# Two transformer layers: causal attention with MLP, then attention with MoE

A Trainium2 kernel in raw Bass, and a series of changes to it. Each change is traced through the code, then its result is given.

Each layer projects Q, K and V in four chunks of 512 tokens, stores them in DRAM, runs attention over 16 units that take turns in four load slots, and adds the output projection to `x_sb`. Layer 0 then runs an MLP whose weights are decoded from codes in 12 pieces, some beside the projection and the rest beside the first MLP chunk. Layer 1 routes tokens to six of 64 experts, scatters rows to sorted slots, runs the expert tiles through six-slot rings, and gathers the weighted results. Each engine that a block uses has its own program there, and semaphore counts per chunk, unit, tile or slot order the loads, matmuls, PSUM evacuations, masks and stores.

## The inputs

The reference program's inputs, by name, type and shape:

~~~text
L0_attn_X: float32 [4, 512, 256]
L0_attn_ln_g: float32 [256]
L0_attn_ln_b: float32 [256]
L0_attn_Wq: float32 [256, 256]
L0_attn_bq: float32 [256]
L0_attn_Wk: float32 [256, 256]
L0_attn_bk: float32 [256]
L0_attn_Wv: float32 [256, 256]
L0_attn_bv: float32 [256]
L0_attn_Wo: float32 [256, 256]
L0_attn_bo: float32 [256]
L0_ffn_gate_W_packed: int32 [2048, 128]
L0_ffn_gate_scales: float32 [2048, 8]
L0_ffn_up_W_packed: int32 [2048, 128]
L0_ffn_up_scales: float32 [2048, 8]
L0_ffn_down_W_packed: int32 [256, 1024]
L0_ffn_down_scales: float32 [256, 64]
L1_attn_Wq: float32 [256, 256]
L1_attn_bq: float32 [256]
L1_attn_Wk: float32 [256, 256]
L1_attn_bk: float32 [256]
L1_attn_Wv: float32 [256, 256]
L1_attn_bv: float32 [256]
L1_attn_Wo: float32 [256, 256]
L1_attn_bo: float32 [256]
L1_ffn_gate_w: float32 [64, 256]
L1_ffn_w_gate_up: float32 [64, 352, 256]
L1_ffn_w_down: float32 [64, 256, 176]
L1_ffn_ws_gate_up: float32 [704, 256]
L1_ffn_ws_down: float32 [256, 352]
~~~

## The kernel

This version passes the check below. Parts that the changes do not touch are left out, as marked.

~~~python
from contextlib import ExitStack
import numpy as np
import concourse.bass as bass
from concourse import mybir
F32 = mybir.dt.float32
F32R = mybir.dt.float32r
BF16 = mybir.dt.bfloat16
I32 = mybir.dt.int32
U32 = mybir.dt.uint32
ALU = mybir.AluOpType
ACT = mybir.ActivationFunctionType
AX_X = mybir.AxisListType.X
P = 128
D = 256
T = 2048
S = 512
B = T // S
CT = 4
CHUNK = CT * P
NCH = T // CHUNK
KD = D // P
NTT = T // P
LN_EPS = 1e-5
NEG = -1e30
class Scope:
    def __init__(self, nc, ctx, tag):
        self.nc, self.ctx, self.tag = nc, ctx, tag
    def sbuf(self, name, shape, dt=F32):
        return self.ctx.enter_context(self.nc.sbuf_tensor(f"{self.tag}_{name}", shape, dt))
    def psum(self, name, shape, dt=F32):
        return self.ctx.enter_context(self.nc.psum_tensor(f"{self.tag}_{name}", shape, dt))
    def sem(self, name):
        return self.ctx.enter_context(self.nc.semaphore(f"{self.tag}_{name}"))
def make_constants(nc, x_dram, x_sb, ident, ident_bf, mask_q):
    with ExitStack() as ctx:
# ... lines 36 to 39 left out
        def _(sp):
            for c in range(NCH):
                sp.dma_start(x_sb[:, c * CT:(c + 1) * CT, :],
                             x_dram[c].rearrange("(i p) d -> p i d", p=P)).then_inc(x_loaded, 16)
            sp.wait_ge(x_loaded, 16 * NCH)
        @block.gpsimd
        def _(pool):
            for t in (ident, ident_bf, mask_q):
                pool.memset(t[:, :], 0.0).then_inc(filled, 1)
            pool.wait_ge(filled, 3)
            for t in (ident, ident_bf):
                pool.affine_select(out=t[:, :], in_=t[:, :], compare_op=ALU.not_equal, fill=1.0, base=0,
                                   pattern=[[-1, P]], channel_multiplier=1).then_inc(shaped, 1)
            pool.affine_select(out=mask_q[:, :], in_=mask_q[:, :], compare_op=ALU.is_ge, fill=NEG, base=0,
                               pattern=[[-1, P]], channel_multiplier=1).then_inc(shaped, 1)
            pool.wait_ge(shaped, 3)
def wait(eng, sem, n):
    if not isinstance(n, int) or n > 0:
        eng.wait_ge(sem, n)
def chunks(eng, body):
    body(0, True)
    with eng.Fori(1, NCH - 1) as c:
        body(c, True)
    body(NCH - 1, False)
class NormStats:
# ... lines 65 to 77 left out
    def on_vector(self, dve, tile, turn=0):
# ... lines 79 to 95 left out
        dve.drain()
    def on_scalar(self, act, turn=0):
        act.wait_ge(self.inv_done, turn + 1)
        act.activation(self.root[:, :], self.inv[:, :], ACT.Sqrt).then_inc(self.root_done, 1)
def token_tile(x, n):
    return x[:, bass.ds(n, 1), :].rearrange("p o d -> p (o d)")
def project_qkv(nc, tag, x_sb, ident, w, affine, q_dram, k_dram, v_dram, heads, pitch):
    hd = D // heads
    with ExitStack() as ctx:
# ... lines 105 to 137 left out
        NQ = 2 * KD
        @block.sync
        def _(sp):
# ... lines 141 to 149 left out
            def body(c, more):
                for j, dst in enumerate((q_dram, k_dram)):
                    sp.wait_ge(lo_done, c * NQ + (j + 1) * KD)
                    for part, t in enumerate((hi, lo)):
                        sp.dma_start(dst[part].rearrange("(k p) t -> p k t", p=P)[:, :, bass.ds(c * CHUNK, CHUNK)],
                                     t[:, j, :, :].bitcast(F32)).then_inc(qk_stored, 16)
                sp.wait_ge(v_written, c * 2 + 2)
                sp.dma_start(v_dram.rearrange("(i p) f -> p i f", p=P)[:, bass.ds(c * CT, CT), :],
                             vs[:, :, :]).then_inc(v_stored, 16)
            chunks(sp, body)
            sp.wait_ge(qk_stored, 16 * 4 * NCH)
            sp.wait_ge(v_stored, 16 * NCH)
        @block.gpsimd
        def _(pool):
            pool.memset(vs[:, :, :], 0.0).then_inc(v_columns_set, 1)
            pool.wait_ge(v_columns_set, 1)
            for i in range(CT):
                pool.memset(v4[:, i, :, hd:hd + 1], 1.0).then_inc(v_columns_set, 1)
        @block.vector
        def _(dve):
            def norm(c):
                ns.on_vector(dve, lambda i: token_tile(x_sb, c * CT + i), c)
                if affine:
# ... lines 173 to 176 left out
                    ns2.on_vector(dve, lambda i: xo[:, i, :], c)
                    wait(dve, affine_loaded, 32 if isinstance(c, int) and c == 0 else 0)
                    for i in range(CT):
                        dve.scalar_tensor_tensor(out=x1[:, i, :], in0=xo[:, i, :], scalar=ns2.mean(i), in1=gb[:, 0, :],
# ... lines 181 to 191 left out
            def body(c, more):
                if more:
                    norm(c + 1)
                wait(dve, qk_stored, c * 64)
                for n in range(NQ):
                    j, m = n // KD, n % KD
                    dve.wait_ge(hi_done, c * NQ + n + 1)
                    dve.scalar_tensor_tensor(out=lo[:, j, m, :], in0=ps_qk[:, n, :], scalar=bqk[:, j, m:m + 1],
                                             in1=hi[:, j, m, :], op0=ALU.add, op1=ALU.subtract).then_inc(lo_done, 1)
                wait(dve, v_stored, c * 16)
                for b in range(2):
                    dve.wait_ge(v_done, c * 2 + b + 1)
                    dve.tensor_tensor(v4[:, 2 * b:2 * b + 2, :, 0:hd],
                                      ps_v[:, b, :, :].rearrange("p i (h c) -> p i h c", c=hd),
                                      bv[:, :].rearrange("p (h c) -> p h c", c=hd).unsqueeze(1)
                                      .to_broadcast([P, 2, heads, hd]), ALU.add).then_inc(v_written, 1)
# ... lines 208 to 222 left out
            def body(c, more):
                if more:
                    roots(c + 1)
                wait(act, qk_stored, c * 64)
                for n in range(NQ):
                    j, m = n // KD, n % KD
                    act.wait_ge(qk_done, c * NQ + n + 1)
                    act.activation(hi[:, j, m, :], ps_qk[:, n, :], ACT.Identity,
                                   bias=bqk[:, j, m:m + 1]).then_inc(hi_done, 1)
                if more:
                    copy_xt(c + 1)
# ... lines 234 to 246 left out
            def body(c, more):
                pe.wait_ge(xt_ready, c + 1)
                for n in range(NQ):
                    j, m = n // KD, n % KD
                    wait(pe, lo_done, (c - 1) * NQ + n + 1)
                    for k in range(KD):
                        ins = pe.matmul(ps_qk[:, n, :], wt[j][:, k, m * P:(m + 1) * P], xt[:, k, :],
                                        start=k == 0, stop=k == KD - 1)
                    ins.then_inc(qk_done, 1)
                for b in range(2):
                    wait(pe, v_written, (c - 1) * 2 + b + 1)
                    for i in range(2):
                        for k in range(KD):
                            ins = pe.matmul(ps_v[:, b, i, :], xt[:, k, (2 * b + i) * P:(2 * b + i + 1) * P],
                                            wt[2][:, k, :], start=k == 0, stop=k == KD - 1)
                    ins.then_inc(v_done, 1)
                if more:
                    turn(c + 1)
# ... lines 265 to 268 left out
UNITS = 16
UF = 64
SLOTS = 4
NEG_ROW = 96
# ... lines 273 to 279 left out
    def plus(self, d):
        return Unit(self.t, self.c + d)
    def exists(self):
        return not isinstance(self.n, int) or 0 <= self.n < UNITS
def attention(nc, tag, ident, ident_bf, mask_q, q_dram, k_dram, v_dram, att_dram,
# ... lines 285 to 292 left out
    with ExitStack() as ctx:
# ... lines 294 to 302 left out
        rsum = s.sbuf("rsum", [P, CT, hu, 1])
        att = s.sbuf("att", [P, CT, UF])
        ps_1 = s.psum("ps_1", [P, 2, S])
        ps_2 = s.psum("ps_2", [P, 2, 2, S])
        ps_o = s.psum("ps_o", [rows, S])
        ps_tr = s.psum("ps_tr", [P, S])
        q_zeroed = s.sem("q_zeroed")
        k_zeroed = s.sem("k_zeroed")
        k_stacks_set = s.sem("k_stacks_set")
        qk_loaded = [s.sem(f"qk_loaded{z}") for z in range(SLOTS)]
        v_loaded = [s.sem(f"v_loaded{z}") for z in range(SLOTS)]
        neg_loaded = [s.sem(f"neg_loaded{z}") for z in range(SLOTS)]
        s1_done = s.sem("s1_done")
        max_done = s.sem("max_done")
        neg_ready = s.sem("neg_ready")
        neg_turned = s.sem("neg_turned")
        neg_copied = s.sem("neg_copied")
        s2_done = s.sem("s2_done")
        exp_done = s.sem("exp_done")
        exp_seen = s.sem("exp_seen")
        masked = s.sem("masked")
# ... lines 324 to 328 left out
        block = ctx.enter_context(nc.Block())
        def loop(eng, body):
            for u in range(-1, SLOTS):
                body(Unit(0, u))
            with eng.Fori(1, UNITS // SLOTS - 1) as t:
                for c in range(SLOTS):
                    body(Unit(t, c))
            for u in range(UNITS - SLOTS, UNITS + 2):
                body(Unit(0, u))
# ... lines 338 to 345 left out
        ng = sum(len(g) for g in groups)
        def group(step, n):
            return sum(len(g) for g in groups[:step]) + n
        def last_exp(j):
            return ((j + 1) * hu - 1) // 2 + 1
        @block.sync
        def _(sp):
            def load(u):
                z = u.slot
                if not u.plus(-SLOTS).exists():
                    sp.wait_ge(q_zeroed, z + 1)
                    sp.wait_ge(k_stacks_set, z + 1)
                b, g = u.n // 4, u.n % 4
                for a, both in enumerate(parts):
                    for dram, stack, blocks in ((q_dram, qs, both[0]), (k_dram, ks, both[1])):
                        for row, half in blocks:
                            src = dram[half][bass.ds(g * UF, UF), bass.ds(b * S, S)]
                            sp.dma_start(stack[a][z][row:row + hd, :, :].bitcast(F32),
                                         src.rearrange("(h d) t -> d h t", d=hd)).then_inc(qk_loaded[z], 16)
            def load_v(u):
# ... lines 366 to 376 left out
            def store_output(u):
                if not u.exists():
                    return
                b, g = u.n // 4, u.n % 4
                sp.wait_ge(normalized, u.n + 1)
                dst = att_dram[bass.ds(b * S, S), bass.ds(g * UF, UF)]
                sp.dma_start(dst.rearrange("(i p) f -> p i f", p=P), att[:, :, :]).then_inc(att_stored, 16)
            def body(u):
                w = u.plus(2)
                if w.exists():
                    if u.plus(-2).exists():
                        sp.wait_ge(s2_done, (u.n - 1) * nx)
                    load(w)
                    if u.plus(-2).exists():
                        sp.wait_ge(pv_done, (u.n - 1) * CT)
                    load_v(w)
                load_maxima(u)
                store_output(u.plus(-2))
            load(Unit(0, 0))
            load_v(Unit(0, 0))
            loop(sp, body)
            sp.wait_ge(att_stored, 16 * UNITS)
        @block.gpsimd
        def _(pool):
            for z in range(SLOTS):
                pool.memset(qs[last_part][z][64:P, :, :].bitcast(F32), 0.0).then_inc(q_zeroed, 1)
            pool.wait_ge(q_zeroed, SLOTS)
            def mask(u):
                if not u.exists():
                    return
                for n in range(nx):
                    pool.wait_ge(exp_done, u.n * nx + n + 1)
                    pool.sem_inc(exp_seen, 1)
                    diagonal = pt[:, 2 * n:2 * n + 2, 0:P]
                    pool.affine_select(out=diagonal, in_=diagonal, compare_op=ALU.is_ge, fill=0.0, base=0,
                                       pattern=[[0, 2], [1, P]], channel_multiplier=-1).then_inc(masked, 1)
            if causal:
                loop(pool, lambda u: mask(u.plus(-1)))
        @block.tensor
        def _(pe):
            def scores_q(u, step, part):
                if not u.exists():
                    return
                i = S1_ORDER[step]
                z = u.slot
                if step == 0 and part == 0:
                    pe.wait_ge(qk_loaded[z], (u.turn + 1) * 16 * n_loads)
                of_step = len(groups[step])
                for n in range((part * of_step + 1) // 2, ((part + 1) * of_step + 1) // 2):
                    g = group(step, n)
                    wait(pe, max_done, u.n * ng + g - 1)
                    bank = (u.c * ng + g) % 2
                    for a_h, h in enumerate(groups[step][n]):
                        out = ps_1[:, bank, a_h * width(i):(a_h + 1) * width(i)]
                        for a in range(len(parts)):
                            rows_a = NEG_ROW if a == last_part else P
                            ins = pe.matmul(out, qs[a][z][0:rows_a, h, i * P:(i + 1) * P],
                                            ks[a][z][0:rows_a, h, 0:width(i)],
# ... lines 435 to 438 left out
                    ins.then_inc(s1_done, 1)
            def scores_k(u, j, part):
                if not u.exists():
                    return
# ... lines 443 to 445 left out
                for n in [n for n in range(nx) if 2 * n // hu == j][part:part + 1]:
                    wait(pe, exp_done, u.n * nx + n - 1)
                    for e in (2 * n, 2 * n + 1):
                        jj, h = e // hu, e % hu
                        out = ps_2[:, n % 2, e % 2, 0:S - off(jj)]
                        for a in range(len(parts)):
                            ins = pe.matmul(out, ks[a][z][:, h, jj * P:(jj + 1) * P], qs[a][z][:, h, off(jj):S],
                                            start=a == 0, stop=a == last_part)
                    ins.then_inc(s2_done, 1)
            def values(u, j):
                if not u.exists():
                    return
                z = u.slot
                if j == 0:
                    pe.wait_ge(v_loaded[z], (u.turn + 1) * 16)
                    wait(pe, o_copied, u.n)
                pe.wait_ge(masked if causal else exp_done, u.n * nx + last_exp(j))
                for h in range(hu):
                    ins = pe.matmul(ps_o[h * pitch:(h + 1) * pitch, off(j):S], vs[z][:, j, h * pitch:(h + 1) * pitch],
                                    pt[:, j * hu + h, 0:S - off(j)], start=j == 0, stop=j == CT - 1)
                ins.then_inc(pv_done, 1)
            def turn_output(u):
                if not u.exists():
                    return
                pe.wait_ge(o_copied, u.n + 1)
                wait(pe, normalized, u.n)
                w = u.plus(2)
                if w.exists():
                    pe.wait_ge(neg_copied, w.n + 1)
                for i in range(CT):
                    ins = pe.transpose(ps_tr[:, i * rows:(i + 1) * rows], osb[:, i * P:(i + 1) * P],
                                       ident[0:rows, 0:rows])
                ins.then_inc(o_turned, 1)
            def turn_maxima(u):
                if not u.exists():
                    return
                pe.wait_ge(neg_ready, u.n + 1)
                wait(pe, normalized, u.n - 2)
                pe.transpose(ps_tr[0:2 * nt, 0:P], neg[:, :, :].bitcast(F32).rearrange("p r n -> p (r n)"),
                             ident[:, :]).then_inc(neg_turned, 1)
            def quarter(u, step, w, j, between):
                scores_q(u, step, 0)
                scores_k(w, j, 0)
                for f in between:
                    f()
                scores_q(u, step, 1)
                scores_k(w, j, 1)
            def body(u):
                v, w = u.plus(-1), u.plus(1)
                quarter(u, 3, v, 0, [lambda: values(u.plus(-2), 2)])
                quarter(w, 0, v, 1, [lambda: values(u.plus(-2), 3)])
                quarter(w, 1, v, 2, [lambda: turn_maxima(u), lambda: values(v, 0)])
                quarter(w, 2, v, 3, [lambda: turn_output(u.plus(-2)), lambda: values(v, 1)])
            loop(pe, body)
        @block.scalar
        def _(act):
            def exps(u, j, parts=(0, 1)):
                if not u.exists():
                    return
                for n in [n for n in range(nx) if 2 * n // hu == j][parts[0]:parts[-1] + 1]:
                    act.wait_ge(s2_done, u.n * nx + n + 1)
                    wait(act, pv_done, (u.n - 1) * CT + (2 * n + 1) // hu + 1)
                    w = S - off(j)
                    act.activation(pt[:, 2 * n:2 * n + 2, 0:w], ps_2[:, n % 2, :, 0:w], ACT.Exp,
                                   scale=scale).then_inc(exp_done, 1)
            def copy_output(u):
                if not u.exists():
# ... lines 513 to 521 left out
                if w.exists():
                    act.wait_ge(neg_loaded[w.slot], (w.turn + 1) * 32)
                act.activation(neg_t[:, :], ps_tr[0:2 * nt, 0:P], ACT.Copy).then_inc(neg_copied, 1)
            def body(u):
                v = u.plus(-1)
                exps(v, 0)
                exps(v, 1)
                copy_output(u.plus(-2))
                copy_maxima(u)
                exps(v, 2)
                exps(v, 3)
            loop(act, body)
        @block.vector
        def _(dve):
            def maxima(u, step):
                if not u.exists():
                    return
                i = S1_ORDER[step]
                for n, hs in enumerate(groups[step]):
                    g = group(step, n)
                    dve.wait_ge(s1_done, u.n * ng + g + 1)
                    dve.tensor_reduce(mx[:, hs[0]:hs[-1] + 1, i], ps_1[:, (u.c * ng + g) % 2, 0:len(hs) * width(i)]
                                      .rearrange("p (h w) -> p h w", h=len(hs)), AX_X, ALU.max).then_inc(max_done, 1)
            def split_maxima(u):
                if not u.exists():
# ... lines 547 to 554 left out
            def normalize(u):
# ... lines 556 to 562 left out
                dve.tensor_tensor(att[:, :, :].rearrange("p i (h c) -> p i h c", c=hd), out[:, :, :, 0:hd],
                                  rsum[:, :, :, :].to_broadcast([P, CT, hu, hd]), ALU.mult).then_inc(normalized, 1)
            def body(u):
                maxima(u, 3)
                split_maxima(u)
                for step in range(3):
                    maxima(u.plus(1), step)
                normalize(u.plus(-2))
            for z in range(SLOTS):
                dve.memset(ks[last_part][z][64:P, :, :].bitcast(F32), 0.0).then_inc(k_zeroed, 1)
                dve.wait_ge(k_zeroed, z + 1)
                dve.memset(ks[last_part][z][NEG_ROW:NEG_ROW + 2, :, :].bitcast(F32), 1.0).then_inc(k_stacks_set, 1)
            loop(dve, body)
PARTS_16 = [(((0, 0), (16, 1), (32, 0), (48, 1)), ((0, 0), (16, 0), (32, 1), (48, 1)))]
PARTS_64 = [(((0, 0), (64, 1)), ((0, 0), (64, 0))), (((0, 0),), ((0, 1),))]
def project_out(nc, tag, x_sb, ident, wo, bo, att_dram, decoder=None, n_decoded=0, xn_all=None):
    with ExitStack() as ctx:
        s = Scope(nc, ctx, tag)
        ns = NormStats(s) if xn_all is not None else None
        w = s.sbuf("w", [P, KD, D])
        b = s.sbuf("b", [P, D])
# ... lines 584 to 596 left out
        def _(sp):
            def load(c):
                sp.dma_start(at[c % 2][:, :, :], att_dram[c * CHUNK:(c + 1) * CHUNK, :]
                             .rearrange("(i p) f -> p i f", p=P)).then_inc(loaded[c % 2], 16)
            load(0)
            sp.dma_start(b[:, :], bo.partition_broadcast(P)).then_inc(weights_loaded, 16)
            sp.dma_start(w[:, :, :], wo.rearrange("(k p) n -> p k n", p=P)).then_inc(weights_loaded, 16)
            load(1)
            for n in range(max(NCH - 2, n_decoded)):
                if n < n_decoded:
                    decoder.load(sp, n)
                if n < NCH - 2:
                    sp.wait_ge(turned, n + 1)
                    load(n + 2)
        @block.gpsimd
        def _(pool):
            pool.wait_ge(weights_loaded, 32)
            for i in range(NTT):
                pool.tensor_tensor(x_sb[:, i, :], x_sb[:, i, :], b[:, :], ALU.add).then_inc(biased, 1)
            for n in range(n_decoded):
                decoder.multiply(pool, n)
# ... lines 618 to 640 left out
        def _(act):
            def copy(c):
                act.wait_ge(turned, c + 1)
                wait(act, made, (c - 1) * CT)
                act.activation(att_t[c % 2][:, :, :], ps_t[:, c % 2, :, :], ACT.Copy).then_inc(copied, 1)
            copy(0)
            for n in range(max(NCH - 1, n_decoded)):
                if n + 1 < NCH:
                    copy(n + 1)
                if n < n_decoded:
                    decoder.convert(act, n)
                if ns:
                    ns.on_scalar(act, n)
            if ns:
                ns.on_scalar(act, NCH - 1)
        @block.vector
        def _(dve):
            if decoder:
                decoder.set_table(dve)
            for c in range(NCH):
                if c < n_decoded:
                    decoder.look_up(dve, c)
                for i in range(CT):
                    dve.wait_ge(biased, c * CT + i + 1)
# ... lines 665 to 676 left out
def mlp(nc, tag, x_sb, ident, w_gate, w_up, w_down, sizes, func, xn_all=None, on_sync=None, on_gpsimd=None,
# ... lines 678 to 680 left out
    with ExitStack() as ctx:
# ... lines 682 to 696 left out
        acted = s.sem("acted")
        gated = s.sem("gated")
        made = s.sem("made")
        added = s.sem("added")
        block = ctx.enter_context(nc.Block())
        def decoding(c, m):
            n = n_decoded + m // 2
            return n if decoder and isinstance(c, int) and c == 0 and m % 2 == 0 and n < decoder.n else None
        def await_decoded(c, n):
            if decoder and isinstance(c, int) and c == 0:
                return n
            return 0
        if on_sync:
            block.sync(on_sync)
        if on_gpsimd:
            block.gpsimd(on_gpsimd)
        @block.vector
        def _(dve):
# ... lines 715 to 726 left out
            def body(c, more):
                for m in range(nm):
                    r = sizes[m]
                    n = decoding(c, m)
                    if n is not None:
                        decoder.look_up(dve, n)
                    dve.wait_ge(acted, c * nm + m + 1)
                    if m == 0:
                        wait(dve, made, c * CT)
                    dve.wait_ge(up_done, c * nm + m + 1)
                    dve.tensor_tensor(inner[0:r, m, :], gs[0:r, m % 2, :], ps_u[0:r, m % 2, :], ALU.mult)\
                        .then_inc(gated, 1)
# ... lines 739 to 751 left out
        def _(act):
            def copy_xt(c):
                act.wait_ge(turned, c + 1)
                wait(act, up_done, c * nm)
                act.activation(xt[:, :, :], ps_t[:, :, :], ACT.Copy).then_inc(xt_ready, 1)
            def body(c, more):
                for m in range(nm):
                    r = sizes[m]
                    n = decoding(c, m)
                    if n is not None:
                        decoder.convert(act, n)
                    if ns and more and m == nm - 1:
                        ns.on_scalar(act, c + 1)
                    act.wait_ge(gate_done, c * nm + m + 1)
                    wait(act, gated, c * nm + m - 1)
                    act.activation(gs[0:r, m % 2, :], ps_g[0:r, m % 2, :], func).then_inc(acted, 1)
                if more:
                    copy_xt(c + 1)
            if ns:
                ns.on_scalar(act)
            copy_xt(0)
            chunks(act, body)
        @block.tensor
        def _(pe):
# ... lines 776 to 782 left out
            def body(c, more):
                pe.wait_ge(xt_ready, c + 1)
                for m in range(nm):
                    r = sizes[m]
                    cols = slice(starts[m], starts[m] + r)
                    wait(pe, decoder and decoder.decoded, await_decoded(c, first(m) if first else 0))
                    for w, ps, freed, done in ((w_gate, ps_g, acted, gate_done), (w_up, ps_u, gated, up_done)):
                        wait(pe, freed, c * nm + m - 1)
                        for k in range(KD):
                            ins = pe.matmul(ps[0:r, m % 2, :], w[:, k, cols], xt[:, k, :],
                                            start=k == 0, stop=k == KD - 1)
                        ins.then_inc(done, 1)
                if more:
                    turn(c + 1)
                wait(pe, decoder and decoder.decoded, await_decoded(c, decoder.n if decoder else 0))
                pe.wait_ge(gated, c * nm + nm)
                for i in range(CT):
                    wait(pe, added, c * CT + i - 1)
# ... lines 801 to 807 left out
PIECE = 512
TABLE = 0xC8643210 - (1 << 32)
class Decoder:
# ... lines 811 to 831 left out
    def load(self, sp, n):
        z, (w, cols) = n % 2, self.place(n)
        wait(sp, self.read, n - 1)
        sp.dma_start(self.code[z][:, :], self.codes[w][:, cols]).then_inc(self.loaded[z], 16)
        sp.dma_start(self.scale[z][:, :], self.scales[w][:, cols].unsqueeze(1).to_broadcast([8, 16, PIECE]))\
            .then_inc(self.loaded[z], 16)
# ... lines 838 to 840 left out
    def look_up(self, dve, n):
# ... lines 842 to 855 left out
        dve.drain()
        dve.tensor_scalar(self.mag[z][:, :, :], self.found[:, :, :], 15, None, ALU.bitwise_and).then_inc(self.read, 1)
    def convert(self, act, n):
        z = n % 2
# ... lines 860 to 870 left out
NE = 64
TOP = 6
FE = 176
FEP = FE // 2
FPAD = 96
NTILE = (T * TOP - NE) // P + NE
NSLOT = NTILE * P
TOP_EPS = 1e-20
def route(nc, tag, ident, gate_w, xn_all, weights, chosen, slot, expert_dram, load_shared):
    with ExitStack() as ctx:
# ... lines 881 to 885 left out
        row = s.sbuf("row", [P, NTT, 1])
        row2 = s.sbuf("row2", [P, NTT, 1])
        shifted = s.sbuf("shifted", [P, NTT, NE])
        exps = s.sbuf("exps", [P, NTT, NE])
        scores = s.sbuf("scores", [P, NTT, NE])
        idx = s.sbuf("idx", [P, NTT, 8], U32)
        idxf = s.sbuf("idxf", [P, NTT, 8])
        mask = [s.sbuf(f"mask{z}", [P, NTT, NE]) for z in range(2)]
        mask_bf = s.sbuf("mask_bf", [P, NTT, NE], BF16)
        before = s.sbuf("before", [P, P], BF16)
        ones = s.sbuf("ones", [P, P], BF16)
        count = s.sbuf("count", [P, NE], I32)
        tiles_i = s.sbuf("tiles_i", [P, NE], I32)
        tiles = s.sbuf("tiles", [P, NE])
        incl = [s.sbuf(f"incl{z}", [P, NE]) for z in range(2)]
        start = s.sbuf("start", [P, NE])
        iota_e = s.sbuf("iota_e", [P, NE])
        iota_t = s.sbuf("iota_t", [P, 2])
        passed = s.sbuf("passed", [P, 2, NE])
        owner = s.sbuf("owner", [P, 2, 1])
        owner_i = s.sbuf("owner_i", [P, 2], I32)
        ps_t = s.psum("ps_t", [P, 2, S])
        ps_l = s.psum("ps_l", [P, 2, S])
# ... lines 909 to 926 left out
        def _(sp):
            sp.dma_start(gw[:, :, :], gate_w.rearrange("(p k) n -> p k n", k=KD)).then_inc(gw_loaded, 16)
            n = load_shared(sp, shared_loaded)
            sp.wait_ge(owned, 1)
            sp.dma_start(expert_dram.rearrange("(p j) -> p j", p=P), owner_i[:, :]).then_inc(owner_stored, 16)
            sp.wait_ge(owner_stored, 16)
            sp.wait_ge(shared_loaded, n)
        @block.gpsimd
        def _(pool):
            pool.memset(ones[:, :], 1.0).then_inc(filled, 1)
            pool.wait_ge(filled, 1)
            pool.affine_select(out=before[:, :], in_=ones[:, :], compare_op=ALU.is_gt, fill=0.0, base=0,
                               pattern=[[1, P]], channel_multiplier=-1).then_inc(shaped, 1)
            pool.iota(iota_e[:, :], pattern=[[1, NE]], base=0, channel_multiplier=0,
                      allow_small_or_imprecise_dtypes=True).then_inc(shaped, 1)
            pool.iota(iota_t[:, :], pattern=[[1, 2]], base=0, channel_multiplier=2,
                      allow_small_or_imprecise_dtypes=True).then_inc(shaped, 1)
        @block.scalar
        def _(act):
            for i in range(NTT):
                act.wait_ge(turned, i + 1)
                if i >= 2:
                    act.wait_ge(logits_done, i - 1)
                act.activation(xt[:, i % 2, :, :], ps_t[:, i % 2, 0:KD * P].rearrange("p (k t) -> p k t", k=KD),
                               ACT.Copy).then_inc(xt_ready, 1)
            act.wait_ge(shifted_done, 1)
            act.activation(exps[:, :, :], shifted[:, :, :], ACT.Exp).then_inc(exps_done, 1)
        @block.tensor
        def _(pe):
# ... lines 956 to 984 left out
        def _(dve):
# ... lines 986 to 1046 left out
            dve.drain()
            dve.tensor_scalar(owner_i[:, :], owner[:, :, 0], float(NE - 1), None, ALU.min).then_inc(owned, 1)
            half = NTT // 2
            for b in range(2):
                dve.tensor_tensor(slot[:, b * half:(b + 1) * half, :], ps_pos[:, b, :, :],
                                  start[:, :].unsqueeze(1).to_broadcast([P, half, NE]), ALU.add)
class Scatter:
    def __init__(self, s, xn_all, chosen, slot, slots, sorted_dram):
        self.xn_all, self.chosen, self.slot, self.slots, self.dram = xn_all, chosen, slot, slots, sorted_dram
        self.picked = s.sbuf("picked", [P, TOP, CT, NE])
# ... lines 1057 to 1067 left out
    def send(self, pool):
        for i in range(NTT):
            if i % CT == 0:
                pool.wait_ge(self.slots_ready, i // CT + 1)
            for k in range(TOP):
                pool.indirect_dma_start(out=self.dram[:, :],
                                        out_offset=bass.IndirectOffsetOnAxis(ap=self.slots[:, k, i:i + 1], axis=0),
                                        in_=self.xn_all[:, i, :], in_offset=None).then_inc(self.scattered, 16)
        pool.wait_ge(self.scattered, 16 * TOP * NTT)
ZERO = 2048
class ZeroFill:
# ... lines 1079 to 1084 left out
    def store(self, sp):
# ... lines 1086 to 1088 left out
        for a in starts:
            n = min(ZERO, size - a)
            sp.dma_start(self.flat[:, a:a + n], self.zero[:, 0:n]).then_inc(self.zeroed, 16)
        sp.wait_ge(self.zeroed, 16 * len(starts))
def experts(nc, tag, ident, w1, w2, expert_dram, sorted_dram, out_dram):
    R = 6
    G = 3
    with ExitStack() as ctx:
# ... lines 1097 to 1132 left out
            def plus(self, d):
                return Tile(self.t, self.c + d)
            def exists(self):
                return not isinstance(self.n, int) or 0 <= self.n < NTILE
        TURNS = NTILE // R
        def loop(eng, body):
            for u in range(-2, R):
                body(Tile(0, u))
            with eng.Fori(1, TURNS - 2) as t:
                for c in range(R):
                    body(Tile(t, c))
            for u in range((TURNS - 2) * R, NTILE + 1):
                body(Tile(0, u))
        @block.gpsimd
        def _(pool):
            for z in range(R):
                pool.memset(wd[z][64:FPAD, :, :], 0.0).then_inc(pads_set, 1)
            pool.wait_ge(pads_set, R)
            pool.memset(hid[:, FE:2 * FPAD], 0.0).then_inc(pads_set, 1)
        @block.sync
        def _(sp):
            sp.wait_ge(pads_set, R + 1)
            def load(u, first):
                z, next_group = u.slot, u.plus(1)
                last = u.n - R + 1 if isinstance(u.n, int) else sp.snap(u.n - R + 1)
                e = sp.value_load(cells[z // G][0:1, z % G:z % G + 1], min_val=0, max_val=NE - 1)
                if not first:
                    sp.wait_ge(gu_done, last)
                sp.dma_start(wgu[z][:, :, :], w1[bass.ds(e, 1)].rearrange("o (p k) f -> p (o k) f", k=KD))\
                    .then_inc(wgu_loaded[z], 16)
                if not first:
                    sp.wait_ge(y_done, last)
                if z % G == G - 1 and next_group.exists():
                    sp.wait_ge(cells_loaded[next_group.slot // G], 16 * (next_group.turn + 1))
                sp.dma_start(wd[z][0:FEP, :, :], w2[bass.ds(e, 1)].rearrange("o (p k) d -> p (o k) d", k=2))\
                    .then_inc(wd_loaded[z], 16)
            def load_cells(u):
                sp.dma_start(cells[u.slot // G][:, :], expert_dram[bass.ds(u.n, G)].unsqueeze(0))\
                    .then_inc(cells_loaded[u.slot // G], 16)
            def step(u, first, more=True):
                load(u, first)
                if u.slot % G == G - 1 and more:
                    load_cells(u.plus(R - G + 1))
# ... lines 1176 to 1186 left out
        def _(pe):
# ... lines 1188 to 1214 left out
            def down(u):
# ... lines 1216 to 1221 left out
                for k in range(2):
                    ins = pe.matmul(ps_y[:, u.bank, 0:D], ht[u.c % 2][:, k, :], wd[u.slot][:, k, :], start=k == 0, stop=k == 1)
                ins.then_inc(y_done, 1)
            pe.wait_ge(pads_set, R + 1)
            def body(u):
                gate_up(u.plus(1))
                turn_h(u)
                turn_x(u.plus(2))
                down(u.plus(-1))
            loop(pe, body)
        @block.scalar
        def _(act):
# ... lines 1234 to 1241 left out
            def gate(u):
# ... lines 1243 to 1245 left out
                act.wait_ge(gated, u.n)
                act.activation(gs[:, :], ps_gu[:, u.bank, 0:FE], ACT.Silu).then_inc(acted, 1)
            def store(u):
                if not u.exists():
# ... lines 1250 to 1257 left out
            def body(u):
                copy_x(u.plus(2))
                gate(u.plus(1))
                if u.plus(2).exists():
                    load_x(u.plus(2 + R))
                store(u.plus(-2))
# ... lines 1264 to 1269 left out
        def _(dve):
            def mul(u):
                if not u.exists():
                    return
                dve.wait_ge(acted, u.n + 1)
                dve.wait_ge(h_turned, u.n)
                dve.tensor_tensor(hid[:, 0:FE], gs[:, :], ps_gu[:, u.bank, FE:2 * FE], ALU.mult).then_inc(gated, 1)
            def copy_h(u):
                if not u.exists():
                    return
                dve.wait_ge(h_turned, u.n + 1)
                if u.plus(-2).exists():
                    dve.wait_ge(y_done, u.n - 1)
                dve.tensor_copy(ht[u.c % 2][:, :, :], ps_h[0:FPAD, 0:2 * P].rearrange("p (k t) -> p k t", k=2))\
                    .then_inc(ht_ready, 1)
            def copy_y(u):
                if not u.exists():
                    return
                if u.plus(-R).exists():
                    dve.wait_ge(y_stored[u.slot], 16 * u.turn)
                dve.wait_ge(y_done, u.n + 1)
                dve.tensor_copy(y[u.slot][:, :], ps_y[:, u.bank, 0:D]).then_inc(y_copied, 1)
            def body(u):
                copy_h(u)
                mul(u.plus(1))
                copy_y(u.plus(-1))
            dve.wait_ge(pads_set, R + 1)
            loop(dve, body)
def gather_add(nc, tag, x_sb, weights, slots, out_dram, y_dram):
    R = 6
    with ExitStack() as ctx:
        s = Scope(nc, ctx, tag)
        got = [s.sbuf(f"got{z}", [P, D]) for z in range(R)]
# ... lines 1303 to 1307 left out
        def _(pool):
            for i in range(NTT):
                for k in range(TOP):
                    n = i * TOP + k
                    if n >= R:
                        pool.wait_ge(added, n - R + 1)
                    pool.indirect_dma_start(out=got[n % R][:, :], out_offset=None, in_=out_dram[:, :],
                                            in_offset=bass.IndirectOffsetOnAxis(ap=slots[:, k, i:i + 1], axis=0))\
                        .then_inc(gathered[n % R], 16)
        @block.vector
        def _(dve):
            for i in range(NTT):
                for k in range(TOP):
                    n = i * TOP + k
                    dve.wait_ge(gathered[n % R], 16 * (n // R + 1))
                    if n:
                        dve.wait_ge(added, n)
                    dve.scalar_tensor_tensor(out=x_sb[:, i, :], in0=got[n % R][:, :], scalar=weights[:, i, k:k + 1],
                                             in1=x_sb[:, i, :], op0=ALU.mult, op1=ALU.add).then_inc(added, 1)
        @block.sync
        def _(sp):
            for c in range(NCH):
                sp.wait_ge(added, (c + 1) * CT * TOP)
                sp.dma_start(y_dram[c].rearrange("(i p) d -> p i d", p=P), x_sb[:, c * CT:(c + 1) * CT, :])\
                    .then_inc(stored, 16)
            sp.wait_ge(stored, 16 * NCH)
def moe(nc, ctx, x_sb, xn_all, ident, gate_w, w1, w2, ws_gate_up, ws_down, sorted_dram, y_dram):
    FS = ws_down.shape[0]
    sizes = [P, P, FS - 2 * P]
    s = Scope(nc, ctx, "moe")
    weights = s.sbuf("weights", [P, NTT, TOP])
    slots = s.sbuf("slots", [P, TOP, NTT], U32)
    sgu = s.sbuf("sgu", [P, KD, 2 * FS])
    sd = s.sbuf("sd", [P, len(sizes), D])
    chosen = s.sbuf("chosen", [P, TOP, NTT, NE])
    slot = s.sbuf("slot", [P, NTT, NE])
    scatter = Scatter(s, xn_all, chosen, slot, slots, sorted_dram)
    expert_dram = nc.dram_tensor("tile_expert", [2 * P], I32, kind="Internal").ap()
    out_dram = nc.dram_tensor("y_sorted", [NSLOT, D], F32, kind="Internal").ap()
    def load_shared(sp, loaded):
        sp.dma_start(sgu[:, :, :], ws_gate_up.rearrange("(p k) f -> p k f", k=KD)).then_inc(loaded, 16)
# ... lines 1349 to 1356 left out
MLP = 2048
BLOCK = 32
SCALE_1 = 0.5
def decoded_mlp(nc, x_sb, ident, wo, bo, att_dram, codes, scales, sorted_dram):
    with ExitStack() as ctx:
        s = Scope(nc, ctx, "mlp_w")
        w_gate, w_up, w_down = (s.sbuf(n, [P, KD, MLP]) for n in ("gate", "up", "down"))
        order = [(w, n) for n in range(MLP // PIECE) for w in (0, 1)] + [(2, n) for n in range(MLP // PIECE)]
        decoder = Decoder(s, codes, scales, [w_gate, w_up, w_down], order)
        zeros = ZeroFill(s, sorted_dram)
        beside_projection = 5
        project_out(nc, "out0", x_sb, ident, wo, bo, att_dram, decoder, beside_projection)
        def on_sync(sp):
            for n in range(beside_projection, decoder.n):
                decoder.load(sp, n)
            zeros.store(sp)
        def on_gpsimd(pool):
            zeros.set(pool)
            for n in range(beside_projection, decoder.n):
                decoder.multiply(pool, n)
        mlp(nc, "mlp", x_sb, ident, w_gate, w_up, lambda m: w_down[:, m % 2, m // 2 * D:(m // 2 + 1) * D],
            [P] * (MLP // P), ACT.Gelu_apprx_tanh, on_sync=on_sync, on_gpsimd=on_gpsimd,
            decoder=decoder, n_decoded=beside_projection, first=lambda m: 2 * (m * P // PIECE + 1))
def program(nc, a, y):
    with ExitStack() as ctx:
        s = Scope(nc, ctx, "all")
        x_sb = s.sbuf("x", [P, NTT, D])
        ident = s.sbuf("ident", [P, P])
        ident_bf = s.sbuf("ident_bf", [P, P], BF16)
        mask_q = s.sbuf("mask_q", [P, P], BF16)
        q_dram = nc.dram_tensor("q_parts", [2, D, T], F32, kind="Internal").ap()
        k_dram = nc.dram_tensor("k_parts", [2, D, T], F32, kind="Internal").ap()
        att_dram = nc.dram_tensor("att", [T, D], F32, kind="Internal").ap()
        first_sem = nc.free_semaphores[0]
        sorted_dram = nc.dram_tensor("x_sorted", [NSLOT, D], F32, kind="Internal").ap()
        make_constants(nc, a["L0_attn_X"], x_sb, ident, ident_bf, mask_q)
        for layer, heads, pitch, causal, parts in ((0, 16, 32, True, PARTS_16), (1, 4, 66, False, PARTS_64)):
            w = {n: a[f"L{layer}_attn_{n}"] for n in ("Wq", "bq", "Wk", "bk", "Wv", "bv", "Wo", "bo")}
            affine = (a["L0_attn_ln_g"], a["L0_attn_ln_b"]) if layer == 0 else None
            v_dram = nc.dram_tensor(f"v{layer}", [T, heads * pitch], F32, kind="Internal").ap()
# ... lines 1397 to 1411 left out
def kernel(**inputs):
# ... lines 1413 to 1437 left out
    aps = {n: nc.dram_tensor(n, v.shape, mybir.dt.from_np(v.dtype), kind="ExternalInput").ap()
           for n, v in arrays.items()}
    y = nc.dram_tensor("y", inp["L0_attn_X"].shape, F32, kind="ExternalOutput").ap()
# ... lines 1441 to 1444 left out
~~~

## The check

Each version is built for the chip and then run in the instruction-level simulator with its race detector on. The run must end, and the outputs must be finite and agree with the reference within bounds. A version can fail by a data race (a PSUM bank conflict among them), a semaphore race, a deadlock, NaN or inf, wrong values, a read of memory that it has not written, or a refusal by the build. The simulator fills memory that was never written with NaN and refuses most reads of bytes that still belong to an earlier tile.

## Change 1, to the kernel above

~~~diff
--- before.py
+++ after.py
@@ -459,7 +459,7 @@
                 if j == 0:
                     pe.wait_ge(v_loaded[z], (u.turn + 1) * 16)
                     wait(pe, o_copied, u.n)
-                pe.wait_ge(masked if causal else exp_done, u.n * nx + last_exp(j))
+                pe.wait_ge(exp_done, u.n * nx + last_exp(j))
                 for h in range(hu):
                     ins = pe.matmul(ps_o[h * pitch:(h + 1) * pitch, off(j):S], vs[z][:, j, h * pitch:(h + 1) * pitch],
                                     pt[:, j * hu + h, 0:S - off(j)], start=j == 0, stop=j == CT - 1)
@@ -469,7 +469,7 @@
                     return
                 pe.wait_ge(o_copied, u.n + 1)
                 wait(pe, normalized, u.n)
-                w = u.plus(2)
+                w = u.plus(1)
                 if w.exists():
                     pe.wait_ge(neg_copied, w.n + 1)
                 for i in range(CT):
@@ -480,7 +480,8 @@
                 if not u.exists():
                     return
                 pe.wait_ge(neg_ready, u.n + 1)
-                wait(pe, normalized, u.n - 2)
+                if u.plus(-2).exists():
+                    pe.wait_ge(normalized, u.n - 1)
                 pe.transpose(ps_tr[0:2 * nt, 0:P], neg[:, :, :].bitcast(F32).rearrange("p r n -> p (r n)"),
                              ident[:, :]).then_inc(neg_turned, 1)
             def quarter(u, step, w, j, between):
@@ -492,10 +493,10 @@
                 scores_k(w, j, 1)
             def body(u):
                 v, w = u.plus(-1), u.plus(1)
-                quarter(u, 3, v, 0, [lambda: values(u.plus(-2), 2)])
-                quarter(w, 0, v, 1, [lambda: values(u.plus(-2), 3)])
-                quarter(w, 1, v, 2, [lambda: turn_maxima(u), lambda: values(v, 0)])
-                quarter(w, 2, v, 3, [lambda: turn_output(u.plus(-2)), lambda: values(v, 1)])
+                quarter(u, 3, v, 0, [lambda: values(u.plus(-2), 3)])
+                quarter(w, 0, v, 1, [lambda: values(v, 0), lambda: turn_output(u.plus(-2))])
+                quarter(w, 1, v, 2, [lambda: turn_maxima(u), lambda: values(v, 1)])
+                quarter(w, 2, v, 3, [lambda: values(v, 2)])
             loop(pe, body)
         @block.scalar
         def _(act):
~~~

The change makes `values` wait on `exp_done` in both layers, alters the waits in `turn_output` and `turn_maxima`, and reorders the `quarter` calls. Two things are to be checked: whether every `pt` diagonal block is masked before `values` reads it in the causal layer, and whether the `o_copied` awaited in `turn_output` can be reached without scores that the Tensor engine issues later.

In the causal layer `hd` is 16, so a unit has `hu` = 4 heads. For each `n`, `exps` writes two `pt` blocks and bumps `exp_done`. `mask` awaits that same count, `u.n * nx + n + 1`, and only then rewrites `pt[:, 2 * n:2 * n + 2, 0:P]` and bumps `masked`. For unit 0, `values` at `j` = 0 now awaits `exp_done` of `last_exp(0)`, 3 // 2 + 1 = 2, and reads blocks 0 to 3 from column 0. Count 1 releases the mask of `n` = 0, count 2 releases the mask of `n` = 1 and the matmuls alike, and no wait joins the Tensor engine to these writes of GpSimd. This is a data race, and on a chip unmasked exponentials could enter the sums.

The second place breaks too. `turn_output(u.plus(-2))` now stands before `scores_k(v, 1, 1)`, while the Scalar body runs both parts of `exps(v, 1)` before `copy_output(u.plus(-2))`. The awaited copy therefore needs scores behind the waiting Tensor engine. That circle needs body 2, where unit 0's output is turned; the race comes first, in body 1 at `values(v, 0)`.

Verdict: it fails with a data race.

Result: the version failed with a data race.

~~~text
RaceCondition: Single-core race (core 0)
READ(att0_pt) without proper synchronization with prior op WRITE(att0_pt) which is Pool instruction #21, but this READ is only synchronized with Pool instructions through #19.
Prior Instruction I-1012 :  PL TensorScalarAffineSelect out=[dt.float32@att0_pt_set:[[8192, 128], [512, 2], [1, 128]]] in=[R[Pool_zero], dt.float32@att0_pt_set:[[8192, 128], [512, 2], [1, 128]]] base=0 pattern=[[0, 2], [1, 128]] channel_multiplier=-1 compare_op=AluOpType.is_ge fill_value=nan  update:S[att0_masked]++1
Current Instruction I-1492 :  PE Matmult wait:S[att0_exp_done]>=2 out=[dt.float32@att0_ps_o_set:[[512, 32], [1, 512]]] in=[dt.float32@att0_pt_set:[[8192, 128], [1, 512]], dt.float32@att0_vs0_set:[[512, 128], [1, 32]]] start_tensor_calc=True stop_tensor_calc=False tile_size=(128, 32) tile_position=(0, 0) 
~~~

## Change 2, to the kernel above

~~~diff
--- before.py
+++ after.py
@@ -306,9 +306,8 @@
         ps_2 = s.psum("ps_2", [P, 2, 2, S])
         ps_o = s.psum("ps_o", [rows, S])
         ps_tr = s.psum("ps_tr", [P, S])
-        q_zeroed = s.sem("q_zeroed")
-        k_zeroed = s.sem("k_zeroed")
-        k_stacks_set = s.sem("k_stacks_set")
+        zero_rows_set = [[None, s.sem(f"k_zero_rows_set{z}")] for z in range(SLOTS)]
+        stack_set = [[s.sem(f"{n}_stack_set{z}") for n in "qk"] for z in range(SLOTS)]
         qk_loaded = [s.sem(f"qk_loaded{z}") for z in range(SLOTS)]
         v_loaded = [s.sem(f"v_loaded{z}") for z in range(SLOTS)]
         neg_loaded = [s.sem(f"neg_loaded{z}") for z in range(SLOTS)]
@@ -352,9 +351,6 @@
         def _(sp):
             def load(u):
                 z = u.slot
-                if not u.plus(-SLOTS).exists():
-                    sp.wait_ge(q_zeroed, z + 1)
-                    sp.wait_ge(k_stacks_set, z + 1)
                 b, g = u.n // 4, u.n % 4
                 for a, both in enumerate(parts):
                     for dram, stack, blocks in ((q_dram, qs, both[0]), (k_dram, ks, both[1])):
@@ -396,11 +392,22 @@
             load_v(Unit(0, 0))
             loop(sp, body)
             sp.wait_ge(att_stored, 16 * UNITS)
+        def set_rows(eng, stacks, is_k, z):
+            stack, zeroed = stacks[last_part][z], zero_rows_set[z][is_k]
+            ins = eng.memset(stack[64:P, :, :].bitcast(F32), 0.0)
+            if is_k:
+                ins.then_inc(zeroed, 1)
+                eng.wait_ge(zeroed, 1)
+                ins = eng.memset(stack[NEG_ROW:NEG_ROW + 2, :, :].bitcast(F32), 1.0)
+            ins.then_inc(stack_set[z][is_k], 1)
+            if is_k:
+                eng.wait_ge(stack_set[z][is_k], 1)
         @block.gpsimd
         def _(pool):
-            for z in range(SLOTS):
-                pool.memset(qs[last_part][z][64:P, :, :].bitcast(F32), 0.0).then_inc(q_zeroed, 1)
-            pool.wait_ge(q_zeroed, SLOTS)
+            set_rows(pool, qs, 0, 0)
+            for z in range(1, SLOTS):
+                set_rows(pool, qs, 0, z)
+                set_rows(pool, ks, 1, z)
             def mask(u):
                 if not u.exists():
                     return
@@ -419,6 +426,9 @@
                     return
                 i = S1_ORDER[step]
                 z = u.slot
+                if step == 0 and part == 0 and not u.plus(-SLOTS).exists():
+                    for sem in stack_set[z]:
+                        pe.wait_ge(sem, 1)
                 if step == 0 and part == 0:
                     pe.wait_ge(qk_loaded[z], (u.turn + 1) * 16 * n_loads)
                 of_step = len(groups[step])
@@ -525,8 +535,9 @@
             def body(u):
                 v = u.plus(-1)
                 exps(v, 0)
-                exps(v, 1)
+                exps(v, 1, (0,))
                 copy_output(u.plus(-2))
+                exps(v, 1, (1,))
                 copy_maxima(u)
                 exps(v, 2)
                 exps(v, 3)
@@ -568,10 +579,7 @@
                 for step in range(3):
                     maxima(u.plus(1), step)
                 normalize(u.plus(-2))
-            for z in range(SLOTS):
-                dve.memset(ks[last_part][z][64:P, :, :].bitcast(F32), 0.0).then_inc(k_zeroed, 1)
-                dve.wait_ge(k_zeroed, z + 1)
-                dve.memset(ks[last_part][z][NEG_ROW:NEG_ROW + 2, :, :].bitcast(F32), 1.0).then_inc(k_stacks_set, 1)
+            set_rows(dve, ks, 1, 0)
             loop(dve, body)
 PARTS_16 = [(((0, 0), (16, 1), (32, 0), (48, 1)), ((0, 0), (16, 0), (32, 1), (48, 1)))]
 PARTS_64 = [(((0, 0), (64, 1)), ((0, 0), (64, 0))), (((0, 0),), ((0, 1),))]
@@ -644,15 +652,13 @@
                 wait(act, made, (c - 1) * CT)
                 act.activation(att_t[c % 2][:, :, :], ps_t[:, c % 2, :, :], ACT.Copy).then_inc(copied, 1)
             copy(0)
-            for n in range(max(NCH - 1, n_decoded)):
+            for n in range(max(NCH, n_decoded)):
                 if n + 1 < NCH:
                     copy(n + 1)
                 if n < n_decoded:
                     decoder.convert(act, n)
-                if ns:
+                if ns and n < NCH:
                     ns.on_scalar(act, n)
-            if ns:
-                ns.on_scalar(act, NCH - 1)
         @block.vector
         def _(dve):
             if decoder:
~~~

The change gives each stack slot its own semaphores, moves most `ks` memsets to GpSimd and the wait to `scores_q`, splits `exps(v, 1)` around `copy_output`, and folds the last `ns.on_scalar` into its loop. Two things are to be checked: whether `load_maxima` and all matmul reads follow the memsets of rows 64 up, and whether the new `copy_output` position leaves no circular wait.

`set_rows` writes rows 64 up of `stacks[last_part][z]`. `load` fills rows 0:64 of that stack: four blocks of 16 under `PARTS_16`, one of 64 in the second part of `PARTS_64`. They share no partition, so `load` needs no wait. A `ks` stack awaits `zeroed` between its zeros and its ones. Before slot z's first matmul, `scores_q` awaits both semaphores of `stack_set[z]`, each bumped once, by its stack's last memset. `scores_k` of that unit stands later on the Tensor queue. The maxima that `load_maxima` moves are reduced from these scores behind `s1_done`, so they follow too.

With `hu` = 4, `exps(v, 1)` is cut into `n` = 2 and `n` = 3; with `hu` = 1 both halves are empty. `copy_output(u.plus(-2))` needs `values(u.plus(-2), 3)`, issued after `scores_k(v, 1, 0)` and before `scores_k(v, 1, 1)`. The first wait for this copy is in `values(v, 0)`, one quarter later, so no circle closes.

In `project_out` with `n_decoded` 0, four passes give `ns.on_scalar` turns 0 to 3, once each.

Verdict: it passes the check.

Result: the version passed the check.

## Change 3, on top of change 2

~~~diff
--- before.py
+++ after.py
@@ -657,8 +657,10 @@
                     copy(n + 1)
                 if n < n_decoded:
                     decoder.convert(act, n)
-                if ns and n < NCH:
+                if ns:
                     ns.on_scalar(act, n)
+            if ns:
+                ns.on_scalar(act, NCH - 1)
         @block.vector
         def _(dve):
             if decoder:
@@ -706,8 +708,10 @@
         added = s.sem("added")
         block = ctx.enter_context(nc.Block())
         def decoding(c, m):
-            n = n_decoded + m // 2
-            return n if decoder and isinstance(c, int) and c == 0 and m % 2 == 0 and n < decoder.n else None
+            if not (decoder and isinstance(c, int) and c == 0):
+                return None
+            left = decoder.n - n_decoded
+            return n_decoded + m * left // nm if m * left // nm > (m - 1) * left // nm else None
         def await_decoded(c, n):
             if decoder and isinstance(c, int) and c == 0:
                 return n
@@ -1370,7 +1374,8 @@
         order = [(w, n) for n in range(MLP // PIECE) for w in (0, 1)] + [(2, n) for n in range(MLP // PIECE)]
         decoder = Decoder(s, codes, scales, [w_gate, w_up, w_down], order)
         zeros = ZeroFill(s, sorted_dram)
-        beside_projection = 5
+        xn_all = s.sbuf("xn_all", [P, NTT, D])
+        beside_projection = 4
         project_out(nc, "out0", x_sb, ident, wo, bo, att_dram, decoder, beside_projection)
         def on_sync(sp):
             for n in range(beside_projection, decoder.n):
~~~

The change calls `ns.on_scalar` on each loop pass and once after it, spreads `decoding` over all `nm` steps, allocates `xn_all`, and sets `beside_projection` to 4. Two things are to be checked: whether `decoding` yields each remaining piece exactly once and in time for the matmuls, and whether every write of `root` in `project_out` is ordered against the Vector engine's reads of it.

`order` lists 12 pieces and `n_decoded` is 4, so `left` is 8 against 16 sizes. `m * left // nm` rises at `m` = 0, from -1 to 0, and at every even `m` after it. That yields pieces 4 to 11 once each, the last at `m` = 14. `first` asks 6 pieces at `m` = 8 and 8 at `m` = 12, while pieces 5 and 7 are taken at `m` = 2 and 6. The first place holds.

`decoded_mlp` allocates `xn_all` but does not hand it to `project_out`, so `ns` is None in that call. In the call that does receive `xn_all`, `n_decoded` keeps its default 0, and the loop of the version it starts from, `range(max(NCH, n_decoded))`, makes four passes. `if ns:` gives turns 0 to 3, and the added call gives turn 3 again: five writes of `root` for four turns.

The fourth and fifth writes both await `inv_done` of 4. Once that count stands, nothing holds the fifth until the fourth has finished. The check meets two unordered writes, a data race.

Verdict: it fails with a data race.

Result: the version failed with a data race.

~~~text
RaceCondition: Single-core race (core 0)
WRITE(out1_root) without proper synchronization with prior op WRITE(out1_root) which is Activation instruction #384, but this WRITE is only synchronized with Activation instructions through #383.
Prior Instruction I-7636 : ACT Activation wait:S[out1_inv_done]>=4 out=[dt.float32@out1_root_set:[[4, 128], [1, 4]]] in=[dt.float32@out1_inv_set:[[4, 128], [1, 4]], 0, 1, 0] func=ActivationFunctionType.Sqrt  update:S[out1_root_done]++1
Current Instruction I-7638 : ACT Activation wait:S[out1_inv_done]>=4 out=[dt.float32@out1_root_set:[[4, 128], [1, 4]]] in=[dt.float32@out1_inv_set:[[4, 128], [1, 4]], 0, 1, 0] func=ActivationFunctionType.Sqrt  update:S[out1_root_done]++1
~~~

## Change 4, on top of change 2

~~~diff
--- before.py
+++ after.py
@@ -905,7 +905,7 @@
         tiles = s.sbuf("tiles", [P, NE])
         incl = [s.sbuf(f"incl{z}", [P, NE]) for z in range(2)]
         start = s.sbuf("start", [P, NE])
-        iota_e = s.sbuf("iota_e", [P, NE])
+        iota_e = s.sbuf("iota_e", [P, NE], BF16)
         iota_t = s.sbuf("iota_t", [P, 2])
         passed = s.sbuf("passed", [P, 2, NE])
         owner = s.sbuf("owner", [P, 2, 1])
@@ -1149,15 +1149,8 @@
                     body(Tile(t, c))
             for u in range((TURNS - 2) * R, NTILE + 1):
                 body(Tile(0, u))
-        @block.gpsimd
-        def _(pool):
-            for z in range(R):
-                pool.memset(wd[z][64:FPAD, :, :], 0.0).then_inc(pads_set, 1)
-            pool.wait_ge(pads_set, R)
-            pool.memset(hid[:, FE:2 * FPAD], 0.0).then_inc(pads_set, 1)
         @block.sync
         def _(sp):
-            sp.wait_ge(pads_set, R + 1)
             def load(u, first):
                 z, next_group = u.slot, u.plus(1)
                 last = u.n - R + 1 if isinstance(u.n, int) else sp.snap(u.n - R + 1)
@@ -1166,8 +1159,7 @@
                     sp.wait_ge(gu_done, last)
                 sp.dma_start(wgu[z][:, :, :], w1[bass.ds(e, 1)].rearrange("o (p k) f -> p (o k) f", k=KD))\
                     .then_inc(wgu_loaded[z], 16)
-                if not first:
-                    sp.wait_ge(y_done, last)
+                sp.wait_ge(pads_set, z + 1) if first else sp.wait_ge(y_done, last)
                 if z % G == G - 1 and next_group.exists():
                     sp.wait_ge(cells_loaded[next_group.slot // G], 16 * (next_group.turn + 1))
                 sp.dma_start(wd[z][0:FEP, :, :], w2[bass.ds(e, 1)].rearrange("o (p k) d -> p (o k) d", k=2))\
@@ -1299,6 +1291,9 @@
                 copy_h(u)
                 mul(u.plus(1))
                 copy_y(u.plus(-1))
+            for z in range(R):
+                dve.memset(wd[z][64:FPAD, :, :], 0.0).then_inc(pads_set, 1)
+            dve.memset(hid[:, FE:2 * FPAD], 0.0).then_inc(pads_set, 1)
             dve.wait_ge(pads_set, R + 1)
             loop(dve, body)
 def gather_add(nc, tag, x_sb, weights, slots, out_dram, y_dram):
@@ -1345,7 +1340,7 @@
     slots = s.sbuf("slots", [P, TOP, NTT], U32)
     sgu = s.sbuf("sgu", [P, KD, 2 * FS])
     sd = s.sbuf("sd", [P, len(sizes), D])
-    chosen = s.sbuf("chosen", [P, TOP, NTT, NE])
+    chosen = s.sbuf("chosen", [P, TOP, NTT, NE], BF16)
     slot = s.sbuf("slot", [P, NTT, NE])
     scatter = Scatter(s, xn_all, chosen, slot, slots, sorted_dram)
     expert_dram = nc.dram_tensor("tile_expert", [2 * P], I32, kind="Internal").ap()
@@ -1370,7 +1365,8 @@
         order = [(w, n) for n in range(MLP // PIECE) for w in (0, 1)] + [(2, n) for n in range(MLP // PIECE)]
         decoder = Decoder(s, codes, scales, [w_gate, w_up, w_down], order)
         zeros = ZeroFill(s, sorted_dram)
-        beside_projection = 5
+        xn_all = s.sbuf("xn_all", [P, NTT, D])
+        beside_projection = 4
         project_out(nc, "out0", x_sb, ident, wo, bo, att_dram, decoder, beside_projection)
         def on_sync(sp):
             for n in range(beside_projection, decoder.n):
~~~

The change stores `iota_e` and `chosen` in bf16, moves the `wd` and `hid` pad memsets to the Vector engine with per-slot waits, allocates `xn_all`, and sets `beside_projection` to 4. Two things are to be checked: whether each `wd[z]` load follows the memset of the rows it overlaps under `pads_set`, and whether every value held in `iota_e` and `chosen` is exact in bf16.

The Vector engine now gives `pads_set` seven increments: one per `wd[z]`, z from 0 to 5, then one for `hid`. `load` writes rows 0:88 of `wd[z]` over memset rows 64:96, and on first use awaits `pads_set` of `z + 1`. All increments come from one engine, whose queue the Trainium skill's "PSUM — Partial Sum Buffer" page calls strict FIFO, so that count covers memset z. Later loads await `y_done`, bumped by matmuls behind `pe.wait_ge(pads_set, R + 1)`. The memsets themselves wait for nothing, so no circle forms, and rows 88:96 keep their zeros.

`iota_e` holds 0 to 63, from `pattern=[[1, NE]]`, and bf16 carries every integer up to 256. `chosen` has one element per pick, tile and expert and, by its name and shape, marks with 0 or 1 which entry of `slot` is meant; the lines that fill it are left out. The slot numbers, up to 20,351, stay F32 in `slot` and `picked` and U32 in `slots`.

With `beside_projection` 4, `n_decoded + m // 2` at even `m` of 16 gives pieces 4 to 11, the rest of the 12. The new `xn_all` is passed to nothing.

Verdict: it passes the check.

Result: the version passed the check.

## Change 5, to the kernel above

~~~diff
--- before.py
+++ after.py
@@ -644,7 +644,7 @@
                 wait(act, made, (c - 1) * CT)
                 act.activation(att_t[c % 2][:, :, :], ps_t[:, c % 2, :, :], ACT.Copy).then_inc(copied, 1)
             copy(0)
-            for n in range(max(NCH - 1, n_decoded)):
+            for n in range(max(NCH, n_decoded)):
                 if n + 1 < NCH:
                     copy(n + 1)
                 if n < n_decoded:
~~~

The change raises the lower bound on the Scalar engine's loop count in `project_out` from `NCH - 1` to `NCH`, leaving the `ns.on_scalar` call after the loop. Two things are to be checked: whether `copy` still runs once per chunk ahead of the steps that need it, and whether each `ns.on_scalar` write of `root` is ordered against the Vector engine's reads of `root`.

`copy(0)` stands before the loop, and inside it `copy(n + 1)` runs only `if n + 1 < NCH`, with `NCH` = 4. Passes 0, 1 and 2 therefore copy chunks 1, 2 and 3, and a pass with `n` = 3 copies nothing. Each chunk is still copied once, in order. In the call from `decoded_mlp`, `n_decoded` is 5 and the loop length stays 5; no `xn_all` is passed there, so `ns` is None.

In the call with `xn_all`, `n_decoded` is 0 and the loop grows from 3 passes to 4. `ns.on_scalar(act, n)` now runs for turns 0, 1, 2 and 3, and the line after the loop, `ns.on_scalar(act, NCH - 1)`, runs turn 3 a second time. That makes five writes of `root`.

The fourth and fifth both await `inv_done` of 4, so the fifth finds its wait already met. By the Trainium skill's "ScalarE: Activation LUTs" page, back-to-back ACTIVATEs overlap, and no semaphore orders this pair. Under the check the two writes are a data race.

Verdict: it fails with a data race.

Result: the version failed with a data race.

~~~text
RaceCondition: Single-core race (core 0)
WRITE(out1_root) without proper synchronization with prior op WRITE(out1_root) which is Activation instruction #384, but this WRITE is only synchronized with Activation instructions through #383.
Prior Instruction I-7630 : ACT Activation wait:S[out1_inv_done]>=4 out=[dt.float32@out1_root_set:[[4, 128], [1, 4]]] in=[dt.float32@out1_inv_set:[[4, 128], [1, 4]], 0, 1, 0] func=ActivationFunctionType.Sqrt  update:S[out1_root_done]++1
Current Instruction I-7632 : ACT Activation wait:S[out1_inv_done]>=4 out=[dt.float32@out1_root_set:[[4, 128], [1, 4]]] in=[dt.float32@out1_inv_set:[[4, 128], [1, 4]], 0, 1, 0] func=ActivationFunctionType.Sqrt  update:S[out1_root_done]++1
~~~
